# A change to a kernel

A Trainium2 kernel in raw Bass. Each change is traced through the code before it is run; then its result is given, and at the end why.

## The inputs

The reference program's inputs, by name, type and shape:

~~~text
L0_attn_a_up_x: float32 [8, 256, 128]
L0_attn_a_W_up: float32 [128, 256]
L0_attn_a_b_up: float32 [256]
L0_attn_a_conv_w: float32 [128, 3]
L0_attn_a_conv_b: float32 [128]
L0_attn_a_W_delta: float32 [128, 128]
L0_attn_a_b_delta: float32 [128]
L0_attn_a_W_B: float32 [128, 64]
L0_attn_a_b_B: float32 [64]
L0_attn_a_W_C: float32 [128, 64]
L0_attn_a_b_C: float32 [64]
L0_attn_a_A_log: float32 [128, 64]
L0_attn_a_D_skip: float32 [128]
L0_attn_a_W_down: float32 [128, 128]
L0_attn_a_b_down: float32 [128]
L0_attn_b_Wq: float32 [128, 128]
L0_attn_b_Wk: float32 [128, 128]
L0_attn_b_Wv: float32 [128, 128]
L0_attn_b_Wo: float32 [128, 128]
L0_attn_b_bo: float32 [128]
L0_ffn_Wqkv: float32 [6, 128, 3072]
L0_ffn_q_scale: float32 [6, 64]
L0_ffn_k_scale: float32 [6, 64]
L0_ffn_Wo: float32 [6, 1024, 128]
L0_ffn_ln_g: float32 [6, 128]
L0_ffn_ln_b: float32 [6, 128]
L0_ffn_W1: float32 [6, 128, 682]
L0_ffn_b1: float32 [6, 682]
L0_ffn_W2: float32 [6, 341, 128]
L0_ffn_b2: float32 [6, 128]
L1_attn_a_beta: float32 [16]
L1_attn_a_Wq: float32 [128, 128]
L1_attn_a_bq: float32 [128]
L1_attn_a_Wk: float32 [128, 128]
L1_attn_a_bk: float32 [128]
L1_attn_a_Wv: float32 [128, 128]
L1_attn_a_bv: float32 [128]
L1_attn_a_Wo: float32 [128, 128]
L1_attn_a_bo: float32 [128]
L1_attn_b_Wq: float32 [128, 128]
L1_attn_b_Wk: float32 [128, 128]
L1_attn_b_Wv: float32 [128, 128]
L1_attn_b_Wo: float32 [128, 128]
L1_attn_b_bo: float32 [128]
L1_ffn_w_gate: float32 [352, 128]
L1_ffn_w_up: float32 [352, 128]
L1_ffn_w_down: float32 [128, 352]
~~~

## The kernel

This version passes the check below. Parts that the changes do not touch are left out, as marked.

~~~python
from contextlib import ExitStack
import numpy as np
import concourse.bass as bass
from concourse import mybir
F32 = mybir.dt.float32
BF16 = mybir.dt.bfloat16
U32 = mybir.dt.uint32
ACT = mybir.ActivationFunctionType
ALU = mybir.AluOpType
AX = mybir.AxisListType
P = 128
B, L, C = 8, 256, 128
T = B * L
TT = T // P
BANK = 512
LN_EPS = 1e-5
def view(ap, dims, off=0):
    return bass.AP(ap.tensor, ap.offset + off, [list(ap.ap[0])] + [list(d) for d in dims])
def need(eng, sem, value):
    if isinstance(value, int) and value <= 0:
        return
    eng.wait_ge(sem, value)
class Mem:
    def __init__(self, nc, tag):
        self.nc, self.tag, self.ctx = nc, tag, ExitStack()
    def __enter__(self):
        self.ctx.__enter__()
        return self
    def __exit__(self, *a):
        return self.ctx.__exit__(*a)
    def sb(self, name, shape, dt=F32):
        return self.ctx.enter_context(self.nc.sbuf_tensor(f"{self.tag}_{name}", shape, dt))
    def ps(self, name, shape, dt=F32):
        return self.ctx.enter_context(self.nc.psum_tensor(f"{self.tag}_{name}", shape, dt))
    def block(self):
        return self.ctx.enter_context(self.nc.Block())
class Net:
    def __init__(self, nc, dram, out, root):
        self.nc, self.d, self.out, self.root = nc, dram, out, root
        self.xT = root.sb("xT", [P, B, L])
        self.zT = root.sb("zT", [P, B, L])
        self.ident = root.sb("ident", [P, P])
        self.identb = root.sb("identb", [P, P], BF16)
# ... lines 44 to 49 stand in the diff
        self.past = []
    def sem(self, name):
        self.in_use.append(self.nc.alloc_semaphore(name))
        return self.in_use[-1]
    def next_sublayer(self):
        self.past, self.in_use = self.in_use, []
    def release_past(self):
        for sem in self.past:
            self.nc.release_semaphore(sem)
        self.past = []
def load_stream(net):
    nc = net.nc
    with Mem(nc, "load") as m:
        xtok = m.sb("xtok", [P, TT, C])
        ptr = [m.ps(f"ptr{i}", [P, BANK]) for i in range(4)]
        x_in, ident_ok, turned, const_ok = (net.sem(f"load_{n}") for n in ("x_in", "ident_ok", "turned", "const_ok"))
        block = m.block()
        @block.sync
        def _(sp):
            sp.dma_start(xtok[:, :, :], net.d["x"].rearrange("b (h p) c -> p (b h) c", p=P)).then_inc(x_in, 16)
        @block.gpsimd
        def _(pool):
            nc.gpsimd.memset(net.ident[:, :], 0.0).then_inc(const_ok, 1)
            nc.gpsimd.memset(net.mean[:, :], 1.0 / C)
            nc.gpsimd.memset(net.ones[:, :], 1.0)
            pool.wait_ge(const_ok, 1)
            nc.gpsimd.affine_select(out=net.ident[:, :], in_=net.ident[:, :], compare_op=ALU.not_equal, fill=1.0,
                                    base=0, pattern=[[-1, P]], channel_multiplier=1).then_inc(ident_ok, 1)
        @block.tensor
        def _(pe):
            pe.wait_ge(ident_ok, 1)
            pe.wait_ge(x_in, 16)
            for t in range(TT):
                ins = nc.tensor.transpose(ptr[t // 4][:, t % 4 * P:(t % 4 + 1) * P], xtok[:, t, :], net.ident[:, :])
                if t % 4 == 3:
                    ins.then_inc(turned, 1)
        @block.scalar
        def _(act):
            act.wait_ge(ident_ok, 1)
            nc.scalar.activation(net.identb[:, :], net.ident[:, :], ACT.Copy)
        @block.vector
# ... lines 91 to 96 stand in the diff
def store_stream(net):
    nc = net.nc
    with Mem(nc, "store") as m:
        xtok = m.sb("xtok", [P, TT, C])
        ptr = [m.ps(f"ptr{i}", [P, BANK]) for i in range(4)]
        turned, copied, stored = (net.sem(f"store_{n}") for n in ("turned", "copied", "stored"))
        out_v = net.out.rearrange("b (h p) c -> p (b h) c", p=P)
        block = m.block()
        @block.tensor
        def _(pe):
            for t in range(TT):
                ins = nc.tensor.transpose(ptr[t // 4][:, t % 4 * P:(t % 4 + 1) * P],
                                          net.xT[:, t // 2, t % 2 * P:(t % 2 + 1) * P], net.ident[:, :])
                if t % 4 == 3:
                    ins.then_inc(turned, 1)
        @block.vector
        def _(dve):
            for q in range(4):
                dve.wait_ge(turned, q + 1)
                nc.vector.tensor_copy(xtok[:, 4 * q:4 * q + 4, :].rearrange("p t c -> p (t c)"), ptr[q][:, :]).then_inc(copied, 1)
        @block.sync
        def _(sp):
            for q in range(4):
                sp.wait_ge(copied, q + 1)
                sp.dma_start(out_v[:, 4 * q:4 * q + 4, :], xtok[:, 4 * q:4 * q + 4, :]).then_inc(stored, 16)
            sp.wait_ge(stored, 64)
SEED = float(0x5F3759DF)
ROOT_STEPS = 10
def inverse_root(nc, dve, sem, done, x, y, t):
    nc.vector.tensor_scalar(y[0].bitcast(U32), x.bitcast(U32), -0.5, SEED, ALU.mult, ALU.add).then_inc(sem, 1)
    for i in range(3):
        old, new = y[i % 2], y[(i + 1) % 2]
        dve.wait_ge(sem, done + 3 * i + 1)
        nc.vector.scalar_tensor_tensor(t[0], old, -0.5, old, ALU.mult, ALU.mult).then_inc(sem, 1)
        dve.wait_ge(sem, done + 3 * i + 2)
        nc.vector.tensor_tensor(t[1], t[0], x, ALU.mult).then_inc(sem, 1)
        dve.wait_ge(sem, done + 3 * i + 3)
        nc.vector.scalar_tensor_tensor(new, t[1], 1.5, old, ALU.add, ALU.mult).then_inc(sem, 1)
def pool_root_step(nc, step, x, y, t):
    if step == 0:
        return nc.gpsimd.tensor_scalar(y[0].bitcast(U32), x.bitcast(U32), -0.5, SEED, ALU.mult, ALU.add)
    i, part = divmod(step - 1, 4)
    old, new = y[i % 2], y[(i + 1) % 2]
    if part == 0:
        return nc.gpsimd.tensor_tensor(t[0], old, old, ALU.mult)
    if part == 1:
        return nc.gpsimd.tensor_tensor(t[1], t[0], x, ALU.mult)
# ... lines 144 to 217 stand in the diff
    for c in chunks:
        act.wait_ge(s["mag_ready"], c + 1)
        nc.scalar.activation(part("ex", c), part("mag", c), ACT.Exp, scale=-1.0).then_inc(s["ex_ready"], 1)
def softplus_ln(nc, act, s, t, chunks):
    part = lambda n, c: t[n][:, c * BANK:(c + 1) * BANK]
    for c in chunks:
        act.wait_ge(s["w1_ready"], c + 1)
        nc.scalar.activation(part("lnw", c), part("w", c), ACT.Ln).then_inc(s["lnw_ready"], 1)
def softplus_dve(nc, dve, s, t, chunks, out):
    part = lambda n, c: t[n][:, c * BANK:(c + 1) * BANK]
    for c in chunks:
        dve.wait_ge(s["pre_ready"], c + 1)
        nc.vector.scalar_tensor_tensor(part("mag", c), part("pre", c), -1.0, part("pre", c), ALU.mult, ALU.max).then_inc(s["mag_ready"], 1)
    for c in chunks:
        dve.wait_ge(s["ex_ready"], c + 1)
        nc.vector.tensor_scalar(part("w", c), part("ex", c), 1.0, None, ALU.add).then_inc(s["w1_ready"], 1)
        dve.wait_ge(s["w1_ready"], c + 1)
        nc.vector.scalar_tensor_tensor(part("err", c), part("w", c), -1.0, part("ex", c), ALU.add, ALU.subtract).then_inc(s["err_ready"], 1)
    for c in chunks:
        dve.wait_ge(s["lnw_ready"], c + 1)
        dve.wait_ge(s["err_ready"], c + 1)
        nc.vector.tensor_tensor(part("tail", c), part("lnw", c), part("err", c), ALU.subtract).then_inc(s["tail_ready"], 1)
        dve.wait_ge(s["tail_ready"], c + 1)
        nc.vector.scalar_tensor_tensor(out(c), part("pre", c), 0.0, part("tail", c), ALU.max, ALU.add).then_inc(s["sp_ready"], 1)
DI, NS, TAPS = 128, 64, 3
NQ = T // BANK
SEQ_Q = BANK // L
def mamba(net, tag):
    nc, d = net.nc, net.d
    p_ = "L0_attn_a_"
    with Mem(nc, tag) as m:
# ... lines 249 to 256 left out
        parts = [m.sb(f"parts{i}", [3 * 32, 2, T], BF16) for i in range(2)]
        pick = m.sb("pick", [3 * 32, 32], BF16)
# ... lines 259 to 263 left out
        w_in, cols_in = net.sem(f"{tag}_w_in"), net.sem(f"{tag}_cols_in")
# ... lines 265 to 275 left out
        with Mem(nc, f"{tag}_in") as mi:
# ... lines 277 to 281 left out
            rest = [mi.sb(f"rest{i}", [P, T]) for i in range(3)]
            low = [mi.sb(f"low{i}", [P, T], BF16) for i in range(3)]
            sp_ = {n: mi.sb(f"sp_{n}", [P, T]) for n in ("pre", "mag", "ex", "w", "err", "lnw", "tail")}
            p_left, p_right, p_delta, p_bc = ([mi.ps(f"p_{n}{i}", [P, BANK]) for i in range(2)] for n in ("left", "right", "delta", "bc"))
            names = ("pad_ok up_ready left_ready right_ready conv0 conv1 conv2 x_ready delta_up pre_ready "
                     "bc_up bc_ready low_ready rest_ready parts_in a_ready mag_ready ex_ready w1_ready err_ready lnw_ready tail_ready sp_ready").split()
            s = {n: net.sem(f"{tag}_{n}") for n in names}
# ... lines 289 to 305 left out
            def _(pe):
# ... lines 307 to 312 left out
                def down(q):
# ... lines 314 to 317 left out
                    nc.tensor.matmul(p_bc[q % 2][:, :], w_bc[:, :], chunk(x, q), start=True, stop=True).then_inc(s["bc_up"], 1)
# ... lines 319 to 327 left out
            def _(act):
# ... lines 329 to 342 left out
                for q in range(NQ):
                    act.wait_ge(s["bc_up"], q + 1)
                    nc.scalar.activation(rest[0][:, q * BANK:(q + 1) * BANK], p_bc[q % 2][:, :], ACT.Identity, bias=cols[:, 4:5]).then_inc(s["bc_ready"], 1)
                    nc.scalar.activation(part(sp_["pre"], q), p_delta[q % 2][:, :], ACT.Identity, bias=cols[:, 3:4]).then_inc(s["pre_ready"], 1)
                for k in range(3):
# ... lines 348 to 350 left out
                    nc.scalar.activation(low[k][:, :], rest[k][:, :], ACT.Copy).then_inc(s["low_ready"], 1)
# ... lines 352 to 354 left out
            def _(dve):
# ... lines 356 to 358 left out
                for k in range(3):
                    nc.vector.tensor_copy(pick[32 * k:32 * k + 32, :], net.identb[0:32, 0:32])
                for q in range(NQ):
                    dve.wait_ge(s["left_ready"], q + 1)
                    tap = lambda k: left[:, SEQ_Q * q:SEQ_Q * (q + 1), k:k + L]
                    pair = lambda t: t[:, q % 2, :].rearrange("p (b l) -> p b l", b=SEQ_Q)
                    need(dve, s["x_ready"], q - 1)
                    nc.vector.tensor_scalar(pair(c0), tap(2), cols[:, 7:8], cols[:, 2:3], ALU.mult, ALU.add).then_inc(s["conv0"], 1)
                    dve.wait_ge(s["conv0"], q + 1)
                    nc.vector.scalar_tensor_tensor(pair(c1), tap(1), cols[:, 6:7], pair(c0), ALU.mult, ALU.add).then_inc(s["conv1"], 1)
                    dve.wait_ge(s["conv1"], q + 1)
                    nc.vector.scalar_tensor_tensor(pair(c2), tap(0), cols[:, 5:6], pair(c1), ALU.mult, ALU.add).then_inc(s["conv2"], 1)
# ... lines 371 to 377 left out
        with Mem(nc, f"{tag}_scan") as ms:
# ... lines 379 to 391 left out
            decay = [ms.ps(f"decay{i}", [P, BANK]) for i in range(2)]
            p_b = [ms.ps(f"p_b{i}", [P, BANK]) for i in range(2)]
            p_c = [ms.ps(f"p_c{i}", [P, BANK]) for i in range(2)]
            p_y = [ms.ps(f"p_y{i}", [P, BANK]) for i in range(CH)]
            names = "first_ok b_spread c_spread b_ready c_ready decayed driven scanned hc_dve hc_pool summed y_ready gate_ready down_ready".split()
            s = {n: net.sem(f"{tag}_scan_{n}") for n in names}
# ... lines 398 to 418 left out
            def _(pe):
                def spread_b(g):
# ... lines 421 to 424 left out
                    nc.tensor.matmul(p_b[g % 2][:, :], view(pick[:, n % 32:n % 32 + 1], [[0, P]]), parts[0][:, n // 32, q * BANK:(q + 1) * BANK],
                                     start=True, stop=True).then_inc(s["b_spread"], 1)
                def spread_c(g):
# ... lines 428 to 434 left out
                    nc.tensor.matmul(p_c[g % 2][:, :], view(pick[:, n % 32:n % 32 + 1], [[0, P]]), parts[1][:, n // 32, q * BANK:(q + 1) * BANK],
                                     start=True, stop=True).then_inc(s["c_spread"], 1)
                def add_y(g):
# ... lines 438 to 441 left out
                    nc.tensor.matmul(p_y[g % CH][:, :], net.ident[:, :], hc[:, g % RING, :], start=c < CH, stop=c >= ALL - CH,
                                     skip_group_check=True).then_inc(s["summed"], 1)
# ... lines 444 to 457 left out
            def _(act):
                act.wait_ge(s["first_ok"], 1)
                tail = lambda t, q: chunk(t, q).rearrange("p (b l) -> p b l", b=SEQ_Q)[:, :, 1:]
                def copy_b(g):
# ... lines 462 to 465 left out
                    nc.scalar.activation(b_all[:, g % AHEAD, :], p_b[g % 2][:, :], ACT.Copy).then_inc(s["b_ready"], 1)
                def decays(g):
# ... lines 468 to 470 left out
                    nc.scalar.activation(decay[g % 2][:, :].rearrange("p (b l) -> p b l", b=SEQ_Q)[:, :, 1:], tail(delta, columns(g)), ACT.Exp,
                                         scale=a_neg[:, state(g):state(g) + 1]).then_inc(s["decayed"], 1)
                def copy_c(g):
                    act.wait_ge(s["c_spread"], g + 1)
                    need(act, s["hc_pool"], pool_count(g) - 2)
                    nc.scalar.activation(c_all[:, pool_count(g) % 2, :], p_c[g % 2][:, :], ACT.Copy).then_inc(s["c_ready"], 1)
# ... lines 477 to 485 left out
            def _(pool):
# ... lines 487 to 492 left out
                def times_c(g):
                    pool.wait_ge(s["c_ready"], pool_count(g))
                    pool.wait_ge(s["scanned"], g + 1)
                    if g >= RING:
                        pool.wait_ge(s["summed"], sums_through[g - RING])
# ... lines 498 to 503 left out
            def _(dve):
# ... lines 505 to 507 left out
                def scan(g):
# ... lines 509 to 513 left out
                    nc.vector.tensor_tensor_scan(h[:, g % RING, :], decay[g % 2][:, :], drive[:, g % AHEAD, :], 0.0,
                                                 ALU.mult, ALU.add).then_inc(s["scanned"], 1)
                def times_c(g):
                    dve.wait_ge(s["scanned"], g + 1)
                    dve.wait_ge(s["c_spread"], g + 1)
                    if g >= RING:
                        dve.wait_ge(s["summed"], sums_through[g - RING])
                    nc.vector.tensor_tensor(hc[:, g % RING, :], h[:, g % RING, :], p_c[g % 2][:, :], ALU.mult).then_inc(s["hc_dve"], 1)
                def finish(half):
                    for j in range(CH):
                        q = CH * half + j
                        dve.wait_ge(s["summed"], sums_through[ALL * (half + 1) - CH + j])
                        need(dve, s["gate_ready"], q - 1)
                        nc.vector.scalar_tensor_tensor(y[:, q % 2, :], chunk(x, q), d_skip[:, :], p_y[j][:, :], ALU.mult, ALU.add).then_inc(s["y_ready"], 1)
# ... lines 528 to 536 left out
                for q in range(NQ):
                    dve.wait_ge(s["down_ready"], q + 1)
                    nc.vector.scalar_tensor_tensor(chunk(net.xT, q), (p_b[q % 2] if q < 2 else p_c[q % 2])[:, :], b_down[:, :], chunk(net.xT, q),
                                                   ALU.add, ALU.add)
DEPTH, HEADS, DH = 6, 16, 64
INNER = HEADS * DH
DIN = int(C * 4 * 2 / 3)
WIN = 32
# ... lines 545 to 548 left out
QB = 64
KW = QB + WIN
PAIRS = HEADS // 2
COUPLES = 4
NU = 2 * COUPLES
PR_RING = 6
# ... lines 555 to 569 left out
def local_transformer(net, tag):
    nc, d = net.nc, net.d
    with Mem(nc, tag) as m:
# ... lines 573 to 582 left out
        s = {n: net.sem(f"{tag}_{n}") for n in "wqkv_in0 wqkv_in1 wo_in w1_in w2_in cols_in const_in".split()}
        WPARTS = 6
        def load_wqkv(sp, k, part):
            own = slice(part * BANK, (part + 1) * BANK)
            sp.dma_start(wqkv[:, k % 2, own], d["L0_ffn_Wqkv"][k][:, own]).then_inc(s[f"wqkv_in{k % 2}"], 16)
# ... lines 588 to 617 left out
        sq = m.sb("sq", [P, 2, BANK])
# ... lines 619 to 637 left out
        var = m.sb("var", [P, 2])
        newton = m.sb("newton", [P, 2, 2, 7])
        diag = m.sb("diag", [P, 2, P])
        xn = m.sb("xn", [P, L])
        g = m.sb("g", [P, 3, L])
        pj = [m.ps(f"pj{i}", [P, BANK]) for i in range(2)]
        fb = m.ps("fb", [P, BANK])
        tb = [[m.ps(f"tb{i}{j}", [P, BANK]) for j in range(2)] for i in range(2)]
        ob = m.ps("ob", [P, BANK])
        names = ("consts rope_ok pad_ok xs_ready projected squared summed_sq rotated summed v_projected v_ready v_moved0 v_moved1 "
                 "root_steps scaled var_in probs_turned probs_copied qk_turned qk_copied scored maxed exped weighted "
                 "pv_ready sum_inv o_copied wo_ready z1_ready xs2_ready centred squared2 var_ready std_steps diag_ready spread "
                 "xn0_ready xn_ready up_ready gelu_ready g_ready down_ready z_ready").split()
        s.update({n: net.sem(f"{tag}_{n}") for n in names})
# ... lines 652 to 663 left out
        def before(ring, step, seq, banks):
            at = next(i for i, e in enumerate(ring) if (e[0], e[2]) == step)
            for i in range(at - banks, at - banks * len(ring), -banks):
                kind, lag, j = ring[i % len(ring)]
                other = seq + ring[at][1] - lag + i // len(ring)
# ... lines 669 to 718 left out
        def _(pool):
            nc.gpsimd.memset(mask[:, :, :, :], 0.0).then_inc(s["consts"], 1)
            done = 1
            for low in (0, QB):
                own = mask[low:low + QB, :, :, :].rearrange("p t i k -> p (t i) k")
                for sign, base in ((1, 0), (-1, WIN)):
                    pool.wait_ge(s["consts"], done)
                    nc.gpsimd.affine_select(out=own, in_=own, compare_op=ALU.is_ge, fill=NEG,
# ... lines 727 to 733 left out
            def scaled_rope(k):
                for which in range(2):
                    own = qkscale[:, k, which, :]
                    nc.gpsimd.tensor_tensor(rope[:, k, :, 2 * which, :], rope0[:, :, 2 * which, :],
                                            view(own, [[0, 2], [1, DH]]), ALU.mult)
                    nc.gpsimd.tensor_tensor(rope[:, k, :, 2 * which + 1, :].rearrange("p t (a c) -> p t a c", a=2),
                                            rope0[:, :, 2 * which + 1, :].rearrange("p t (a c) -> p t a c", a=2),
                                            view(own, [[0, 2], [-DH // 2, 2], [1, DH // 2]], DH // 2),
                                            ALU.mult).then_inc(s["rope_ok"], 1)
            def add_parts(a, par, u):
                pool.wait_ge(s["rotated"], QK_UNITS * a + u + 1)
                nc.gpsimd.tensor_tensor(qk[:, u, :], qk[:, u, :], rb[:, u % 2, :], ALU.add).then_inc(s["summed"], 1)
            def scale(a, par, u):
                pool.wait_ge(s["root_steps"], ROOT_ALL * a + ROOT_ALL)
                pool.wait_ge(s["summed"], QK_UNITS * a + u + 1)
                r = view(rinv[:, u * 8:(u + 1) * 8], [[1, 8], [0, DH]])
                nc.gpsimd.tensor_tensor(heads8(qk[:, u, :]), heads8(qk[:, u, :]), r, ALU.mult).then_inc(s["scaled"], 1)
            def root(a, par, step):
# ... lines 752 to 759 left out
            def norm_p(c, par, k):
                pool.wait_ge(s["sum_inv"], COUPLES * c + k // 2 + 1)
                at = pr[:, (NU * c + k) % PR_RING, :, WIN:WIN + KW]
                nc.gpsimd.tensor_tensor(at, at, view(rsum[:, k // 2, k % 2, 0:1], [[1, 4], [0, KW]]), ALU.mult).then_inc(s["weighted"], 1)
            def iteration(run):
                run(add_parts, 2, 6)
                run(root, 2, 0)
                run(root, 2, 1)
                run(root, 2, 2)
                run(root, 2, 3)
                run(root, 2, 4)
                run(add_parts, 2, 7)
                run(root, 2, 5)
                run(root, 2, 6)
                run(root, 2, 7)
                run(root, 2, 8)
                run(root, 2, 9)
                run(norm_p, 3, 0)
                run(norm_p, 3, 1)
                run(root, 2, 10)
                run(norm_p, 3, 2)
                run(root, 2, 11)
# ... lines 782 to 809 left out
        def _(pe):
# ... lines 811 to 839 left out
            def score(c, par, kk):
# ... lines 841 to 847 left out
                for h, low in ((0, 0), (1, 1), (0, 1), (1, 0)):
                    own, first = slice(h * DH, (h + 1) * DH), int(t + low > 0)
                    nc.tensor.matmul(sc[h][low * QB:(low + 1) * QB, 0:4 * KW], net.identb[own, own],
                                     mask[own, first, :, :].rearrange("p i k -> p (i k)"), start=True, stop=False, skip_group_check=True)
                for i in range(4):
                    for h, low in ((0, 0), (1, 1), (0, 1), (1, 0)):
                        own, p, q = slice(h * DH, (h + 1) * DH), 4 * half + i, QB * (2 * t + low)
# ... lines 855 to 857 left out
            def turn_probs(c, par, kk):
                banks = free_pair("probs", c, kk)
                pe.wait_ge(s["weighted"], NU * c + 2 * kk + 2)
                for h in range(2):
                    for i in range(4):
                        for low in range(2):
                            rows, at = slice(low * QB, (low + 1) * QB), (4 * h + i) * QB
# ... lines 865 to 879 left out
            def turn_qk(b, par, j):
                banks = free_pair("qk", b, j)
                pe.wait_ge(s["scaled"], QK_UNITS * b + 2 * j + 2)
                for half in range(2):
                    for i in range(4):
                        for low in range(2):
                            rows, at = slice(low * QB, (low + 1) * QB), (4 * half + i) * QB
# ... lines 887 to 897 left out
            def centre(e, par, _):
                pe.wait_ge(s["xs2_ready"], 2 * e + 2)
                pe.wait_ge(s["z1_ready"], e + 1)
                nc.tensor.matmul(fb[:, 0:L], net.center[:, :], xs2[:, :], start=True, stop=True).then_inc(s["centred"], 1)
            def variance(e, par, _):
                pe.wait_ge(s["squared2"], e + 1)
                for t in range(2):
                    ins = nc.tensor.matmul(fb[:, L + t:L + t + 1], sq2[:, t * P:(t + 1) * P], net.mean[:, :], start=True, stop=True)
                ins.then_inc(s["var_ready"], 1)
            def spread(e, par, _):
# ... lines 908 to 910 left out
                ins.then_inc(s["spread"], 1)
# ... lines 912 to 969 left out
        def _(act):
            def square(a, par, u):
                act.wait_ge(s["projected"], QK_UNITS * a + u + 1)
                need(act, s["summed_sq"], QK_UNITS * a + u - 1)
                nc.scalar.activation(sq[:, u % 2, :], projection_bank("rotated", u)[:, :], ACT.Square).then_inc(s["squared"], 1)
            def copy_v(b, par, j):
# ... lines 976 to 980 left out
                nc.scalar.activation(v[:, par, j // 2, j % 2 * 8:(j % 2 + 1) * 8, :], heads8(projection_bank("v_ready", j)[:, :]),
                                     ACT.Copy).then_inc(s["v_ready"], 1)
# ... lines 983 to 991 left out
            def copy_probs(c, par, j):
# ... lines 993 to 995 left out
                nc.scalar.activation(prT[:, kk % PT_RING, low, :], pair_of_banks("probs", kk)[low][:, :], ACT.Copy).then_inc(s["probs_copied"], 1)
            def copy_qk(b, par, i):
# ... lines 998 to 1003 left out
                nc.scalar.activation((qT, kT)[which][:, par, :, first:first + QB],
                                     pair_of_banks("qk", j)[low][:, :].rearrange("p (a t) -> p a t", t=QB), ACT.Copy).then_inc(s["qk_copied"], 1)
            def square2(e, par, _):
                act.wait_ge(s["centred"], e + 1)
                nc.scalar.activation(sq2[:, :], fb[:, 0:L], ACT.Square)
                nc.scalar.activation(cen[:, :], fb[:, 0:L], ACT.Copy).then_inc(s["squared2"], 1)
# ... lines 1010 to 1074 left out
        def _(dve):
            z = net.zT
            def shift_in(n, par, _):
# ... lines 1078 to 1081 left out
                for own, to, count in ((slice(0, h), 0, L), (slice(h, C), 1, L - 1)):
                    nc.vector.tensor_reduce(xs[own, par, to:to + count], z[own, n % B, 0:count].rearrange("p (t o) -> p t o", o=1),
                                            AX.X, ALU.add).then_inc(s["xs_ready"], 1)
            def rotate(a, par, u):
                t, which, dep = u // 4, u // 2 % 2, a // B
                bank = projection_bank("rotated", u)
                dve.wait_ge(s["squared"], QK_UNITS * a + u + 1)
# ... lines 1089 to 1099 left out
            def sum_squares(a, par, u):
                dve.wait_ge(s["squared"], QK_UNITS * a + u + 1)
                if u == 0:
                    need(dve, s["root_steps"], ROOT_ALL * (a - 2) + 1)
                nc.vector.tensor_reduce(ss[:, par, 8 * u:8 * u + 8], heads8(sq[:, u % 2, :]), AX.X, ALU.add).then_inc(s["summed_sq"], 1)
            def maxima(c, par, k):
                dve.wait_ge(s["scored"], COUPLES * c + k // 2 + 1)
                scores = pair_of_banks("score", k // 2)[k % 2]
                nc.vector.tensor_reduce(nmax[:, k, :], scores[:, 0:4 * KW].rearrange("p (i k) -> p i k", i=4),
                                        AX.X, ALU.max, negate=True).then_inc(s["maxed"], 1)
# ... lines 1110 to 1122 left out
            def residual1(e, par, _):
# ... lines 1124 to 1126 left out
                for own, to, count in ((slice(0, h), 0, L), (slice(h, C), 1, L - 1)):
                    nc.vector.tensor_tensor(xs2[own, to:to + count], z[own, e % B, 0:count], fb[own, 0:count], ALU.add).then_inc(s["xs2_ready"], 1)
                need(dve, s["z_ready"], B + e - 1)
                nc.vector.tensor_tensor(z1[:, e % 2, :], z[:, e % B, :], fb[:, 0:L], ALU.add).then_inc(s["z1_ready"], 1)
            def add_eps(e, par, _):
# ... lines 1132 to 1134 left out
                nc.vector.tensor_scalar(newton[:, :, :, 3], view(fb[:, L:L + 2], [[0, 2], [1, 2]]), LN_EPS, -0.5,
                                        ALU.add, ALU.mult).then_inc(s["var_in"], 1)
# ... lines 1137 to 1152 left out
            def affine(e, par, _):
                if e == 0:
                    dve.wait_ge(s["cols_in"], 16 * 9)
                dve.wait_ge(s["spread"], e + 1)
                nc.vector.scalar_tensor_tensor(fb[:, L:2 * L], fb[:, 0:L], cols[:, e // B, 7:8], cen[:, :], ALU.mult, ALU.mult).then_inc(s["xn0_ready"], 1)
            def gate(e, par, j):
                dve.wait_ge(s["gelu_ready"], 3 * e + 3)
                dve.wait_ge(s["up_ready"], 3 * e + (2 if j == 0 else 3))
                at = L if j != 1 else 0
                nc.vector.scalar_tensor_tensor(g[0:FT[j], j, :], fb[0:FT[j], at:at + L], cols[0:FT[j], e // B, j:j + 1], g[0:FT[j], j, :],
                                               ALU.add, ALU.mult).then_inc(s["g_ready"], 1)
            def residual2(f, par, _):
                dve.wait_ge(s["down_ready"], f + 1)
                dve.wait_ge(s["z1_ready"], f + 1)
                nc.vector.scalar_tensor_tensor(z[:, f % B, :], fb[:, 0:L], cols[:, f // B, 6:7], z1[:, f % 2, :],
                                               ALU.add, ALU.add).then_inc(s["z_ready"], 1)
# ... lines 1169 to 1230 left out
NH, HD = 16, 8
SLO = NH
SHI = L // SLO
def turn_weights(nc, pe, w_in, bank, ident, sem):
    for i in range(w_in.shape[1]):
        ins = nc.tensor.transpose(bank[:, i * C:(i + 1) * C], w_in[:, i, :], ident[:, :])
    ins.then_inc(sem, 1)
def dense_attention(net, tag):
    nc, d = net.nc, net.d
    p_ = "L0_attn_b_"
    EE = NH * NH
    PR = EE * HD
    A_DVE = 13
    with Mem(nc, tag) as m:
# ... lines 1245 to 1247 left out
        w_in_ok, bo_in = net.sem(f"{tag}_w_in"), net.sem(f"{tag}_bo_in")
# ... lines 1249 to 1264 left out
        bank = [m.ps(f"bank{i}", [P, BANK]) for i in range(8)]
# ... lines 1266 to 1269 left out
        s = {n: net.sem(f"{tag}_{n}") for n in names}
        block = m.block()
        @block.tensor
        def _(pe):
# ... lines 1274 to 1282 left out
            def sum_products(t):
# ... lines 1284 to 1289 left out
                ins.then_inc(s["summed"], 1)
# ... lines 1291 to 1298 left out
            for a in range(NH):
                ins = nc.tensor.transpose(bank[a // 4][:, a % 4 * P:(a % 4 + 1) * P], o_all[:, a, :, :].rearrange("p s c -> p (s c)"), net.ident[:, :])
                if a % 4 == 3:
                    ins.then_inc(s["turned"], 1)
# ... lines 1303 to 1307 left out
        def _(act):
            act.wait_ge(s["w_turned"], 1)
            nc.scalar.activation(wT[:, :, :].rearrange("p i c -> p (i c)"), bank[7][:, :], ACT.Copy).then_inc(s["w_ready"], 1)
            def copy(t):
                act.wait_ge(s["projected"], t + 1)
                need(act, s["prod_dve"], t - 3)
                nc.scalar.activation(qkv[:, t, :], bank[t % 4][:, 0:3 * C], ACT.Copy).then_inc(s["qkv_ready"], 1)
            def exps(t):
# ... lines 1316 to 1318 left out
                nc.scalar.activation(pr[:, t % 2, :], sh[:, t % 2, :], ACT.Exp, scale=float(HD) ** -0.5).then_inc(s["exped"], 1)
# ... lines 1320 to 1325 left out
            for q in range(4):
                act.wait_ge(s["turned"], q + 1)
                nc.scalar.activation(yT[:, :, 4 * q:4 * q + 4, :], view(bank[q][:, 0:1], [[SHI, B], [P, 4], [1, SHI]]), ACT.Copy).then_inc(s["yT_ready"], 1)
# ... lines 1329 to 1334 left out
        def _(pool):
            def part(t):
                pool.wait_ge(s["qkv_ready"], t + 1)
                need(pool, s["summed"], t - 1)
                products(nc.gpsimd, t, A_DVE, NH, qkv[:, t, 0:1]).then_inc(s["prod_pool"], 1)
            def weigh(t):
# ... lines 1341 to 1344 left out
                nc.gpsimd.tensor_tensor(view(pv[:, t % 2, 0:1], [[PR // NH, NH], [NH, HD], [1, NH]]), p, v, ALU.mult).then_inc(s["weighed"], 1)
# ... lines 1346 to 1352 left out
        def _(dve):
# ... lines 1354 to 1358 left out
            def maxima(t):
                dve.wait_ge(s["summed"], t + 1)
                rows = e[t % 2][:, 0:EE].rearrange("p (a b) -> p a b", a=NH)
                need(dve, s["shifted"], t - 1)
                nc.vector.tensor_reduce(mx[:, t % 2, :], rows, AX.X, ALU.max).then_inc(s["maxed"], 1)
# ... lines 1364 to 1367 left out
            def sum_probs(t):
                dve.wait_ge(s["exped"], t + 1)
                nc.vector.tensor_reduce(sums[:, t % 2, :], pr[:, t % 2, :].rearrange("p (a b) -> p a b", a=NH), AX.X, ALU.add).then_inc(s["psummed"], 1)
# ... lines 1371 to 1374 left out
            def sum_values(t):
                dve.wait_ge(s["weighed"], t + 1)
                need(dve, s["o_ready"], t - 1)
                nc.vector.tensor_reduce(o[:, t % 2 * P:(t % 2 + 1) * P], pv[:, t % 2, :].rearrange("p (o b) -> p o b", b=NH), AX.X, ALU.add).then_inc(s["u_ready"], 1)
            def divide(t):
                dve.wait_ge(s["inverted"], t + 1)
                dve.wait_ge(s["u_ready"], t + 1)
                nc.vector.tensor_tensor(o_all[:, :, t, :], o[:, t % 2 * P:(t % 2 + 1) * P].rearrange("p (a c) -> p a c", c=HD),
                                        view(inv[:, t % 2, 0:1], [[1, NH], [0, HD]]), ALU.mult).then_inc(s["o_ready"], 1)
# ... lines 1384 to 1401 left out
def linear_attention(net, tag):
# ... lines 1403 to 1408 left out
    with Mem(nc, tag) as m:
# ... lines 1410 to 1412 left out
        w_in_ok, cols_in = net.sem(f"{tag}_w_in"), net.sem(f"{tag}_cols_in")
# ... lines 1414 to 1425 left out
        scale = m.sb("scale", [P, 1])
# ... lines 1427 to 1437 left out
        bank = [m.ps(f"bank{i}", [P, BANK]) for i in range(8)]
        names = ("w_turned w_ready heads_ok blocks_ok grown scaled shrunk projected v_ready mag_ready ex_ready w1_ready err_ready lnw_ready "
                 "tail_ready sp_ready summed_k qks_ready prod_ready spread av_ready num_ready den_up den_ready o_ready out_ready pre_ready").split()
        s = {n: net.sem(f"{tag}_{n}") for n in names}
        flat = lambda t: t.rearrange("p b l -> p (b l)")
        part = lambda t, c: t[:, c * BANK:(c + 1) * BANK]
# ... lines 1444 to 1446 left out
        def _(pe):
# ... lines 1448 to 1455 left out
            def spread(u):
# ... lines 1457 to 1459 left out
                nc.tensor.matmul(bank[4 + u % 2][:, 0:nr * L], blocks[:, :], prod[:, u % 2, 0:nr, :].rearrange("p r l -> p (r l)"),
                                 start=True, stop=True).then_inc(s["spread"], 1)
# ... lines 1462 to 1492 left out
        def _(act):
# ... lines 1494 to 1496 left out
            nc.scalar.activation(wT[:, :, :].rearrange("p i c -> p (i c)"), bank[7][:, :], ACT.Copy).then_inc(s["w_ready"], 1)
            def argument(c):
                act.wait_ge(s["projected"], c + 1)
                nc.scalar.activation(part(sp_["pre"], c), bank[c % 8][:, :], ACT.Identity, bias=shrunk_bias[:, c // NQ:c // NQ + 1],
                                     scale=shrink[:, :]).then_inc(s["pre_ready"], 1)
# ... lines 1502 to 1512 left out
        def _(pool):
            q, k = qk[:, 0, :, :], qk[:, 1, :, :]
            for u, (step, r0, nr) in enumerate(UNITS_L):
# ... lines 1516 to 1521 left out
                if u == 1:
                    for j in range(1, B):
                        pool.wait_ge(s["summed_k"], j)
                        nc.gpsimd.tensor_tensor(ksum[:, j, :], ksum[:, j - 1, :], k[:, j, :], ALU.add).then_inc(s["summed_k"], 1)
# ... lines 1526 to 1530 left out
        def _(dve):
            nc.vector.tensor_reduce(of_head[:, :], net.ident[:, :].rearrange("p (a c) -> p a c", c=HD), AX.X, ALU.add).then_inc(s["heads_ok"], 1)
            dve.wait_ge(s["heads_ok"], 1)
            nc.vector.tensor_copy(blocks[:, :].rearrange("p (a c) -> p a c", c=HD), view(of_head[:, 0:1], [[1, NH], [0, HD]])).then_inc(s["blocks_ok"], 1)
            dve.wait_ge(s["grown"], 1)
            nc.vector.tensor_scalar(scale[:, :], grow[:, :], float(HD) ** 0.5, None, ALU.mult).then_inc(s["scaled"], 1)
            dve.wait_ge(s["scaled"], 1)
            nc.vector.reciprocal(shrink[:, :], scale[:, :]).then_inc(s["shrunk"], 1)
# ... lines 1539 to 1543 left out
            def weigh(u):
                step, r0, nr = UNITS_L[u]
                dve.wait_ge(s["spread"], u + 1)
# ... lines 1547 to 1582 left out
def fp4_sems(net, tag, name):
    return {n: net.sem(f"{tag}_{name}_{n}") for n in ("am", "scale", "inv0", "inv", "a", "expo", "magic", "moved", "q", "out")}
# ... lines 1585 to 1588 left out
def fp4_max(nc, t, s, src):
    nc.vector.tensor_reduce(t["am"][:, :], in_blocks(src), AX.X, ALU.max, apply_absolute_value=True).then_inc(s["am"], 1)
def fp4_scale(nc, dve, t, s, count, src, free):
    need(dve, s["out"], free)
    dve.wait_ge(s["am"], count)
    nc.vector.tensor_scalar(t["scale"][:, :], t["am"][:, :], 1.0 / 6.0, 1e-12, ALU.mult, ALU.max).then_inc(s["scale"], 1)
    dve.wait_ge(s["scale"], count)
    nc.vector.reciprocal(t["inv0"][:, :], t["scale"][:, :]).then_inc(s["inv0"], 1)
    dve.wait_ge(s["inv0"], count)
    nc.vector.tensor_scalar(t["inv"][:, :], t["inv0"][:, :], TIES_DOWN, None, ALU.mult).then_inc(s["inv"], 1)
    dve.wait_ge(s["inv"], count)
    nc.vector.tensor_tensor(in_blocks(t["a"][:, :]), in_blocks(src), per_block(t["inv"][:, :]), ALU.mult).then_inc(s["a"], 1)
    dve.wait_ge(s["a"], count)
    nc.vector.tensor_scalar(t["expo"][:, :].bitcast(U32), t["a"][:, :].bitcast(U32), EXPONENT, None, ALU.bitwise_and).then_inc(s["expo"], 1)
    dve.wait_ge(s["expo"], count)
    nc.vector.tensor_scalar(t["magic"][:, :], t["expo"][:, :], 1.0, MAGIC, ALU.max, ALU.mult).then_inc(s["magic"], 1)
def fp4_round(eng, ops, t, s, count):
    eng.wait_ge(s["magic"], count)
    ops.tensor_tensor(t["moved"][:, :], t["a"][:, :], t["magic"][:, :], ALU.add).then_inc(s["moved"], 1)
    eng.wait_ge(s["moved"], count)
    ops.tensor_tensor(t["q"][:, :], t["moved"][:, :], t["magic"][:, :], ALU.subtract).then_inc(s["q"], 1)
def fp4_times_scale(eng, ops, t, s, count, out):
    eng.wait_ge(s["q"], count)
    ops.tensor_tensor(in_blocks(out), in_blocks(t["q"][:, :]), per_block(t["scale"][:, :]), ALU.mult).then_inc(s["out"], 1)
def fp4_weights(net, tag):
    nc, d = net.nc, net.d
    with Mem(nc, f"{tag}_w") as m:
# ... lines 1616 to 1620 left out
        pad_ok, w_in, turned = (net.sem(f"{tag}_w_{n}") for n in ("pad_ok", "w_in", "turned"))
        def prefetch(sp):
            for j, rows in enumerate(DF_TILES):
                for i, name in enumerate(("L1_ffn_w_gate", "L1_ffn_w_up")):
                    sp.dma_start(raw[0:rows, (2 * j + i) * C:(2 * j + i + 1) * C], d[name][j * P:j * P + rows, :]).then_inc(w_in, 16)
            sp.dma_start(raw[:, WIDE:], d["L1_ffn_w_down"]).then_inc(w_in, 16)
        normalise(net, tag, prefetch)
        bank = [m.ps(f"bank{i}", [P, BANK]) for i in range(3)]
# ... lines 1629 to 1840 left out
        bank = [m.ps(f"bank{i}", [P, BANK]) for i in range(8)]
# ... lines 1842 to 1941 left out
            nc.vector.tensor_reduce(sums[:, :], ex[:, :, :], AX.X, ALU.add).then_inc(s["summed"], 1)
# ... lines 1943 to 1958 left out
        net = Net(nc, dram, out, root)
# ... lines 1960 to 1966 left out
def shape_constants():
# ... lines 1968 to 1975 left out
    scale = np.power(base[None, :], power[:, None]).astype(f32)
# ... lines 1977 to 1997 left out
~~~

## The check

Each version is built for the chip and then run in the instruction-level simulator with its race detector on. The run must end, and the outputs must be finite and agree with the reference within bounds. A version can fail by a data race, a semaphore race, a deadlock, NaN or inf, wrong values, a read of memory that it has not written, or a refusal by the build. The simulator fills memory that was never written with NaN and refuses most reads of bytes that still belong to an earlier tile. The race detector takes semaphore waits and drains, with what follows from them, as order. Queue order serves between TensorE's matmuls and transposes, except in the row-tile case below; on another engine it does not order a compute instruction's write after an earlier compute instruction's read, whatever the distance. It also counts as data races, when nothing orders them, two engines on one PSUM bank and 32-partition quadrant, reads included; two matmuls from different row tiles of one tiling mode into one bank and quadrant; and two Pool instructions in which different Q7 cores both read or both write the same 16 partitions, the cores being counted from each operand's start partition. A wait on an engine's compute instruction covers its earlier compute instructions. Most reads of SBUF or PSUM bytes last written under another tensor's name are refused, padding included.

## Change 1, to the kernel above

~~~diff
--- before.py
+++ after.py
@@ -44,6 +44,7 @@
         self.center = root.sb("center", [P, P])
         self.mean = root.sb("mean", [P, 1])
         self.ones = root.sb("ones", [P, P])
+        self.pick = root.sb("pick", [P, BANK // P, P])
         self.w_gate_up = root.sb("w_gate_up", [P, 2, 352])
         self.w_down4 = root.sb("w_down4", [P, 3, C])
         self.in_use = []
@@ -91,6 +92,8 @@
         def _(dve):
             dve.wait_ge(ident_ok, 1)
             nc.vector.tensor_scalar(net.center[:, :], net.ident[:, :], 1.0 / C, None, ALU.subtract)
+            for j in range(BANK // P):
+                nc.vector.tensor_reduce(net.pick[:, j, :], view(net.ident[:, :], [[0, P], [P * P // BANK, BANK // P]], j), AX.X, ALU.add)
             for q in range(4):
                 dve.wait_ge(turned, q + 1)
                 nc.vector.tensor_copy(net.xT[:, 2 * q:2 * q + 2, :].rearrange("p b l -> p (b l)"), ptr[q][:, :])
@@ -144,74 +147,86 @@
     if part == 2:
         return nc.gpsimd.tensor_scalar(t[0], t[1], -0.5, 1.5, ALU.mult, ALU.add)
     return nc.gpsimd.tensor_tensor(new, t[0], old, ALU.mult)
+def warm(nc, net, bank, count):
+    for _ in range(count):
+        nc.tensor.matmul(bank, net.identb[:, :], view(net.identb[:, :], [[0, BANK // P], [1, P]]), start=True, stop=True)
 def normalise(net, tag, prefetch):
     nc = net.nc
     with Mem(nc, f"{tag}_ln") as m:
         NT = BANK // P
         NC = T // BANK
+        GAP = P // NC
         sq = m.sb("sq", [P, T])
-        var = m.sb("var", [P, TT])
-        root = [m.sb(f"root{i}", [P, TT]) for i in range(2)]
-        tmp = [m.sb(f"tmp{i}", [P, TT]) for i in range(2)]
-        diag = m.sb("diag", [P, T])
-        p_cen = [m.ps(f"p_cen{i}", [P, BANK]) for i in range(NC)]
-        p_bc = [m.ps(f"p_bc{i}", [P, BANK]) for i in range(NC)]
-        p_var = p_bc[NC - 1]
-        centred, squared, copied, summed, roots, diag_dve, diag_act, spread = (
-            net.sem(f"{tag}_ln_{n}") for n in ("centred", "squared", "copied", "summed", "roots", "diag_dve", "diag_act", "spread"))
+        var = m.sb("var", [P, NC, NT])
+        root = [m.sb(f"root{i}", [P, P]) for i in range(2)]
+        tmp = [m.sb(f"tmp{i}", [P, NC, NT]) for i in range(2)]
+        rootT = m.sb("rootT", [P, P])
+        p_cen = m.ps("p_cen", [P, NC, BANK])
+        p_bc = m.ps("p_bc", [P, NC, BANK])
+        p_var, p_rootT, p_idle = p_bc[:, NC - 1, 0:P], p_bc[:, NC - 2, 0:P], p_bc[:, 0, :]
+        cleared, centred, squared, summed, roots, turned, copied, spread = (
+            net.sem(f"{tag}_ln_{n}") for n in ("cleared", "centred", "squared", "summed", "roots", "turned", "copied", "spread"))
         x = net.xT[:, :, :].rearrange("p b l -> p (b l)")
         z = net.zT[:, :, :].rearrange("p b l -> p (b l)")
         part = lambda t, q: t[:, q * BANK:(q + 1) * BANK]
+        by_tile = lambda t: t.rearrange("p (q c) -> p q c", c=GAP)[:, :, 0:NT]
         block = m.block()
         @block.sync
         def _(sp):
             prefetch(sp)
         @block.gpsimd
         def _(pool):
+            for r in root:
+                nc.gpsimd.memset(r[:, :], 0.0).then_inc(cleared, 1)
             for sem in net.past:
                 pool.sem_clear(sem)
         @block.tensor
         def _(pe):
+            def centre(q):
+                nc.tensor.matmul(p_cen[:, q, :], net.center[:, :], part(x, q), start=True, stop=True).then_inc(centred, 1)
+            def variance(q):
+                pe.wait_ge(squared, q + 1)
+                for j in range(NT):
+                    t, at = NT * q + j, GAP * q + j
+                    ins = nc.tensor.matmul(p_var[:, at:at + 1], sq[:, t * P:(t + 1) * P], net.mean[:, :], start=True, stop=True)
+                return ins
+            centre(0)
+            centre(1)
             for q in range(NC):
-                nc.tensor.matmul(p_cen[q][:, :], net.center[:, :], part(x, q), start=True, stop=True).then_inc(centred, 1)
-            for t in range(TT):
-                if t % NT == 0:
-                    pe.wait_ge(squared, t // NT + 1)
-                ins = nc.tensor.matmul(p_var[:, t:t + 1], sq[:, t * P:(t + 1) * P], net.mean[:, :], start=True, stop=True)
+                if q + 2 < NC:
+                    centre(q + 2)
+                ins = variance(q)
             ins.then_inc(summed, 1)
-            for q in range(NC):
-                if q < NC // 2:
-                    pe.wait_ge(diag_dve, q + 1)
-                else:
-                    pe.wait_ge(diag_act, q - NC // 2 + 1)
-                nc.tensor.matmul(p_bc[q][:, :], net.ones[:, :], part(diag, q), start=True, stop=True).then_inc(spread, 1)
+            warm(nc, net, p_idle, 8)
+            pe.wait_ge(roots, 1 + ROOT_STEPS)
+            nc.tensor.transpose(p_rootT, root[1][:, :], net.ident[:, :]).then_inc(turned, 1)
+            pe.wait_ge(copied, 1)
+            for pair in ((0, 1), (2, 3)):
+                for j in range(NT):
+                    for q in pair:
+                        rows = slice(GAP * q, GAP * (q + 1))
+                        ins = nc.tensor.matmul(p_bc[:, q, j * P:(j + 1) * P], net.pick[rows, j, :], rootT[rows, :], start=True, stop=True)
+                ins.then_inc(spread, 1)
         @block.scalar
         def _(act):
             for q in range(NC):
                 act.wait_ge(centred, q + 1)
-                nc.scalar.activation(part(sq, q), p_cen[q][:, :], ACT.Square).then_inc(squared, 1)
-            act.wait_ge(roots, 1 + ROOT_STEPS)
-            for t in range(TT // 2, TT):
-                ins = nc.scalar.activation(diag[:, t * P:(t + 1) * P], net.ident[:, :], ACT.Copy, scale=root[1][:, t:t + 1])
-                if t % NT == NT - 1:
-                    ins.then_inc(diag_act, 1)
+                nc.scalar.activation(part(sq, q), p_cen[:, q, :], ACT.Square).then_inc(squared, 1)
+            for q in range(NC):
+                nc.scalar.activation(part(z, q), p_cen[:, q, :], ACT.Copy)
+            act.wait_ge(turned, 1)
+            nc.scalar.activation(rootT[:, :], p_rootT, ACT.Copy).then_inc(copied, 1)
         @block.vector
         def _(dve):
+            dve.wait_ge(summed, 1)
+            nc.vector.tensor_scalar(var[:, :, :], by_tile(p_var), LN_EPS, None, ALU.add).then_inc(roots, 1)
+            dve.wait_ge(cleared, 2)
+            dve.wait_ge(roots, 1)
+            inverse_root(nc, dve, roots, 1, var[:, :, :], [by_tile(r[:, :]) for r in root], [t[:, :, :] for t in tmp])
+            dve.wait_ge(copied, 1)
             for q in range(NC):
-                dve.wait_ge(squared, q + 1)
-                nc.vector.tensor_copy(part(z, q), p_cen[q][:, :]).then_inc(copied, 1)
-            dve.wait_ge(summed, 1)
-            nc.vector.tensor_scalar(var[:, :], p_var[:, 0:TT], LN_EPS, None, ALU.add).then_inc(roots, 1)
-            dve.wait_ge(roots, 1)
-            inverse_root(nc, dve, roots, 1, var[:, :], [r[:, :] for r in root], [t[:, :] for t in tmp])
-            dve.wait_ge(roots, 1 + ROOT_STEPS)
-            for q in range(NC // 2):
-                nc.vector.tensor_tensor(part(diag, q).rearrange("p (t c) -> p t c", c=P), view(net.ident[:, :], [[0, NT], [1, P]]),
-                                        view(root[1][:, q * NT:q * NT + 1], [[1, NT], [0, P]]), ALU.mult).then_inc(diag_dve, 1)
-            for q in range(NC):
-                dve.wait_ge(spread, q + 1)
-                dve.wait_ge(copied, q + 1)
-                nc.vector.tensor_tensor(part(z, q), part(z, q), p_bc[q][:, :], ALU.mult)
+                dve.wait_ge(spread, q // 2 + 1)
+                nc.vector.tensor_tensor(part(z, q), part(z, q), p_bc[:, q, :], ALU.mult)
     net.release_past()
 def softplus_exp(nc, act, s, t, chunks):
     part = lambda n, c: t[n][:, c * BANK:(c + 1) * BANK]
~~~

### Trace

1. The diff, hunk by hunk.
- Hunk 1: new root tensor `net.pick`, fp32 `[128, 4, 128]`.
- Hunk 2: four `tensor_reduce` calls in `load_stream` fill `net.pick[:, j, :]` from a view of `net.ident`.
- Hunk 3, memory: `diag` goes, `root[i]` becomes `[P, P]`, `rootT` is new; `p_cen` and `p_bc` become four-bank tensors; `p_var` is `p_bc` bank 3, `p_rootT` bank 2, `p_idle` bank 0. New semaphores `cleared`, `turned`; `copied` and `spread` change meaning; `diag_dve` and `diag_act` go.
- Hunk 3, engines: Pool zeroes `root`; TensorE gains `warm`, a transpose and 16 row-tiled matmuls; the `z` copy moves from VectorE to ScalarE.

2. What does `pick` hold? `NT = 4`, `NC = 4`, `GAP = 32`. The view is `[[0, 128], [32, 4]]` at offset j, since `P * P // BANK = 32`. Partition p sums `ident[p, j + 32k]` for k = 0..3, repeated over 128 columns. So `pick[p, j, :]` is 1 where p % 32 = j, else 0. The highest column read is 3 + 96 = 99, inside the row. `dve.wait_ge(ident_ok, 1)` precedes the reads. `pick` is read only in a later block, the same position as `net.center`, which VectorE writes one line earlier; all four slices are written under the name `pick`.

3. Space. PSUM is 4 + 4 = 8 banks as before. `pick` adds 2 KiB per partition for the whole kernel. The allocations of the larger sublayers are left out, so no total can be formed.

4. Centre, square, variance. TensorE issues centre 0, 1, 2, variance 0, centre 3, variance 1, 2, 3. `centred` rises 1..4 in q order, and ScalarE waits `centred >= q + 1` before reading bank q of `p_cen`. `variance(q)` waits `squared >= q + 1`; square q needs only centre q, already issued, so no cycle forms. While ScalarE reads `p_cen` bank 0, TensorE writes banks 1 and 2 and later `p_bc` bank 3: different banks. Columns: q = 0 gives 0..3, q = 1 gives 32..35, q = 3 gives 96..99. Each is a single matmul with `start=True`, which clears bits and leaves data. `by_tile(p_var)` is `[P, 4, 0:4]` of groups of 32, exactly the 16 written columns, so no unwritten PSUM is read. `summed` rides on the last matmul.

5. Root buffers. Does the seed write race the memset? `dve.wait_ge(cleared, 2)` stands before `inverse_root`. The two memsets write different tensors, each starting at partition 0, so the same Q7 core holds the same partitions in both. `roots` goes 1 after `var`, 2 after the seed, then 3 per step to 11 = `1 + ROOT_STEPS`. Steps write `y[1]`, `y[0]`, `y[1]`, so `root[1]` is final. TensorE waits `roots >= 11` before the transpose; through VectorE's wait on `cleared`, the zero columns are ordered before it too. All 128 columns of `root[1]` are written: rows 32q + j of the transpose hold tile 4q + j, all others hold 0.

6. `warm`. Eight matmuls, bf16 `identb` by a `[[0, 4], [1, 128]]` view, N = 512, fill `p_bc` bank 0. `identb` is written in the load block. No other engine touches bank 0 until `spread >= 1`. These use the full array, and the later writes to bank 0 are in the 32-row mode and come after `pe.wait_ge(copied, 1)`. That wait follows from `turned`, an increment on a later TensorE instruction, which covers the warm matmuls. The overwrite is ordered by semaphores.

7. Transpose and copy. The transpose writes `p_bc` bank 2, columns 0..127, fp32 in and out. ScalarE waits `turned >= 1`, reads it, writes `rootT`, increments `copied`. TensorE overwrites bank 2 (q = 2) only after `copied >= 1`. Bank 3 is overwritten at q = 3; VectorE's read of `p_var` came before `roots = 1`, and TensorE has waited for 11. Both reuses are closed by those waits.

8. Row tiles, the riskiest new place. `rows` starts at 0, 32, 64, 96 for both `pick` and `rootT`, K = 32, M = 128, output from partition 0. The Trainium skill, "TensorE: Matmul & The Clock Gate", gives 0/32/64/96 as the tile positions, taken from the operands' start partitions, and reports four K = 32 row tiles measured together. Do two row tiles share a bank? Order: (j0, q0), (j0, q1), (j1, q0), ..., (j3, q1), then the same for q = 2, 3. Row tile q writes only `p_bc[:, q, ...]`, bank q. The Trainium skill, "PSUM — Partial Sum Buffer", forbids different row tiles in one bank at the same time; here each bank has one tile, and four matmuls of one tile keep queue order. The earlier full-array writes to banks 0, 2, 3 are behind `copied`.

9. Values. out[m, n] = sum over k of `pick[32q + k, j, m] * rootT[32q + k, n]` = `rootT[32q + j, n]` = the inverse root of token n of tile 4q + j, for every channel m. It lands in columns 128j + n of bank q, matching `part(z, q)`, whose column 128j + n is token 512q + 128j + n. For q = 3, j = 3: row 99, tile 15, tokens 1920..2047. The unused rows are zeros, so 0 times 0 brings no NaN. Sixteen matmuls fill all four banks.

10. The moved `z` copy. ScalarE reads `p_cen` banks 0..3 after its own waits `centred >= 4`; no other engine reads `p_cen` now, and TensorE writes it no more. The copies carry no increment. Are they ordered before VectorE's read-modify-write of `z`? `copied` sits on the later ScalarE instruction, the `rootT` copy, and by the check's rule a wait on it covers earlier ones. `dve.wait_ge(copied, 1)` precedes the multiply loop. The removed waits `squared` and `copied >= q + 1` on VectorE went with the old copy and are thereby replaced.

11. Final multiply and bank conflict. `spread` reaches 1 on matmul (j3, q1), 2 on (j3, q3). q = 0, 1 wait for 1; q = 2, 3 wait for 2. Does the increment on tile 1 cover tile 0's last matmul? The check says a wait on an engine's compute instruction covers its earlier compute instructions, and the Trainium skill, "TensorE: Matmul & The Clock Gate", states that matmuls finish in program order so one increment on the last tile is sound. While VectorE reads banks 0 and 1, TensorE writes 2 and 3. One PSUM input per VectorE instruction, `p_bc[:, q, :]`. ScalarE has left bank 2 by then.

12. Semaphores. Each has one incrementing engine, with monotone counts: `cleared` 2, `turned` 1, `copied` 1 (two waiters), `spread` 2. Eight names before, eight after. The `sem_clear` loop touches only `net.past`. The `prefetch` DMA writes `raw`, which none of this reads. The callers of `normalise` other than `fp4_weights` are left out.

13. Weighing. No fault was found in the printed lines. The riskiest new access is the set of 32-row matmuls into `p_bc`, closed by the index `p_bc[:, q, j * P:(j + 1) * P]`, one bank per row tile, and by `pe.wait_ge(copied, 1)`. The remaining doubts are build-side: the tile at partition 96, the multi-bank PSUM tensors and 2 KiB more of lasting SBUF. The forecast is a pass.

Verdict before the run: it passes the check (chance of passing: 77 in 100).

### Result

The version passed the check.

## Why change 1 passed

A near version failed with a data race:

~~~text
PsumBankConflict: PSUM bank conflict (core 0): DVE READ(mamba_ln_p_bc) and the earlier PE WRITE(mamba_ln_p_bc) both use PSUM bank 4, partitions 0-31, and nothing orders them: the earlier instruction is PE instruction #58 and engine DVE is only synchronized with PE instructions through #49.
Prior Instruction I-193 :  PE Matmult out=[dt.float32@mamba_ln_p_bc_set+384:[[2048, 128], [1, 128]]] in=[dt.float32@mamba_ln_rootT_set:[[128, 32], [1, 128]], dt.float32@net_pick_set+384:[[512, 32], [1, 128]]] start_tensor_calc=True stop_tensor_calc=True tile_size=(32, 128) tile_position=(0, 0) 
[cut]
~~~

From that version to this one:

~~~diff
--- before.py
+++ after.py
@@ -202,8 +202,9 @@
             nc.tensor.transpose(p_rootT, root[1][:, :], net.ident[:, :]).then_inc(turned, 1)
             pe.wait_ge(copied, 1)
-            for j in range(NT):
-                for q in range(NC):
-                    rows = slice(GAP * q, GAP * (q + 1))
-                    ins = nc.tensor.matmul(p_bc[:, q, j * P:(j + 1) * P], net.pick[rows, j, :], rootT[rows, :], start=True, stop=True)
+            for pair in ((0, 1), (2, 3)):
+                for j in range(NT):
+                    for q in pair:
+                        rows = slice(GAP * q, GAP * (q + 1))
+                        ins = nc.tensor.matmul(p_bc[:, q, j * P:(j + 1) * P], net.pick[rows, j, :], rootT[rows, :], start=True, stop=True)
                 ins.then_inc(spread, 1)
         @block.scalar
@@ -224,8 +225,7 @@
             inverse_root(nc, dve, roots, 1, var[:, :, :], [by_tile(r[:, :]) for r in root], [t[:, :, :] for t in tmp])
             dve.wait_ge(copied, 1)
-            for j in range(NT):
-                own = z.rearrange("p (q c) -> p q c", q=NC)[:, :, j * P:(j + 1) * P]
-                dve.wait_ge(spread, j + 1)
-                nc.vector.tensor_tensor(own, own, p_bc[:, :, j * P:(j + 1) * P], ALU.mult)
+            for q in range(NC):
+                dve.wait_ge(spread, q // 2 + 1)
+                nc.vector.tensor_tensor(part(z, q), part(z, q), p_bc[:, q, :], ALU.mult)
     net.release_past()
 def softplus_exp(nc, act, s, t, chunks):
~~~

The place most exposed was the hand-over of `p_bc` from TensorE to VectorE at the end of `normalise`. The rule, from the check and from the PSUM page cited in step 8: two engines may not be in one bank and quadrant unordered, even at different addresses.

This version loops `for pair in ((0, 1), (2, 3)):` outermost, so `ins.then_inc(spread, 1)` fires only when all eight matmuls of two banks are done. `dve.wait_ge(spread, q // 2 + 1)` then lets VectorE read `p_bc[:, q, :]`, a bank that TensorE writes no more; meanwhile TensorE works in the other two banks.

The near version looped j outermost and incremented `spread` after each j. VectorE, past `dve.wait_ge(spread, j + 1)` at j = 0, read `p_bc[:, :, j * P:(j + 1) * P]`, columns 0..127 of all four banks, while TensorE still wrote j = 1..3 into the same banks. The message fits: I-193 writes `p_bc` at +384, reads `net_pick_set+384`, tile position (0, 0), which is j = 3, q = 0. It is PE instruction #58 and VectorE is synchronized only through #49, likely the j = 0, q = 3 matmul, nine earlier in that loop. The columns were disjoint, the bank was not. On a chip this pairing raises `PSUM_COLLISION` per that page; not run.

The trace in hindsight. Step 11 decided it: "While VectorE reads banks 0 and 1, TensorE writes 2 and 3", with `spread` at 1 after (j3, q1) and 2 after (j3, q3). Step 13 ranked the row-tile writes and `pe.wait_ge(copied, 1)` as riskiest; the near version broke at step 11's hand-over instead. The pass settles the build doubts: the row tile at partition 96, the four-bank PSUM tensors, the extra 2 KiB per partition. Step 3 (SBUF total) and step 12 (other callers of `normalise`) rested on left-out lines and said so.

To carry over. When a semaphore lets VectorE start reading a multi-bank PSUM tensor that TensorE is still filling, list for each semaphore value the banks read and the banks still to be written; the split has to fall between banks or quadrants, since disjoint columns of one bank and quadrant still collide.
